# A change to a kernel

A Trainium2 kernel in raw Bass. Each change is traced through the code before it is run; then its result is given, and at the end why.

## The inputs

From the reference program:

~~~python
kernel_name = 'mk_metaformer_d1_conv_nhwc256_r4_46091d'
~~~

The reference program's inputs, by name, type and shape:

~~~text
x: float32 [16, 56, 56, 64]
L0_conv_W_qkv: float32 [64, 192]
L0_conv_W_proj: float32 [64, 64]
L0_conv_b_proj: float32 [64]
L0_conv_W_k: float32 [64, 64]
L0_conv_W_gt: float32 [64, 64]
L0_ffn_gate_w: float32 [64, 8]
L0_ffn_gate_b: float32 [8]
L0_ffn_w1: float32 [8, 64, 256]
L0_ffn_b1: float32 [8, 256]
L0_ffn_w2: float32 [8, 256, 64]
L0_ffn_b2: float32 [8, 64]
~~~

## The kernel

This version passes the check below. Parts that the changes do not touch are left out, as marked.

~~~python
from contextlib import ExitStack
import concourse.bass as bass
from concourse import mybir
F32 = mybir.dt.float32
BF16 = mybir.dt.bfloat16
I32 = mybir.dt.int32
U32 = mybir.dt.uint32
ALU = mybir.AluOpType
ACT = mybir.ActivationFunctionType
AX = mybir.AxisListType.X
B, N, C = 16, 3136, 64
TP = 112
# ... lines 13 to 20 left out
H, HD = 8, C // 8
# ... lines 22 to 24 left out
MP = QP * QT
SC = MP // 3
E, F = 8, 256
CAP = -(-5 * B * N // (4 * E))
XG, XU = 10, 5
XROWS = TP * XG
XC = CAP // XROWS
# ... lines 32 to 35 left out
PARTS = 3
# ... lines 37 to 41 left out
FMAX = 3.4028234e38
assert NT * TP == N and NS * TP == ND and MP == MN + 1 and XC * XROWS == CAP and XG == 2 * XU and CLEAR * B * TP == DUMP
class Chain:
    def __init__(self, eng, sem):
        self.eng, self.sem, self.n = eng, sem, 0
    def then(self, ins):
        self.n += 1
        ins.then_inc(self.sem, 1)
        self.eng.wait_ge(self.sem, self.n)
    def after(self, ins, behind):
        self.n += 1
        ins.then_inc(self.sem, 1)
        if self.n > behind:
            self.eng.wait_ge(self.sem, self.n - behind)
    def all(self):
        if self.n:
            self.eng.wait_ge(self.sem, self.n)
    def clear(self):
        self.eng.sem_clear(self.sem)
# ... lines 61 to 63 left out
def tensors(nc, ctx):
    def sb(name, shape, dt=F32):
        return ctx.enter_context(nc.sbuf_tensor(name, shape, dt))
    def ps(name, shape, dt=F32):
        return ctx.enter_context(nc.psum_tensor(name, shape, dt))
    def sem(name):
        return ctx.enter_context(nc.semaphore(name))
    return sb, ps, sem
def over(ap, shape):
    return ap.to_broadcast(shape)
def constants(nc, k, d):
    with ExitStack() as ctx:
        sb, ps, sem = tensors(nc, ctx)
        loaded, made, zeroed, turned = (sem(x) for x in ("c_loaded", "c_made", "c_zeroed", "c_turned"))
        k.spent = (loaded, made, zeroed, turned)
# ... lines 79 to 82 left out
        def _(sp):
            n = 0
            for dst, src in ((k.wk[0:C, :], d.wk), (k.wk[C:2 * C, :], d.wk), (raw[:, :], d.wk),
                             (k.wgt[:, :], d.wgt), (k.wqkv[:, :], d.wqkv),
                             (k.wproj[0:C, :], d.wproj), (k.wproj[C:C + 1, :], d.bproj.unsqueeze(0)),
                             (k.wgate[0:C, :], d.wgate), (k.wgate[C:C + 1, :], d.bgate.unsqueeze(0))):
                sp.dma_start(dst, src).then_inc(loaded, 16)
                n += 16
            sp.wait_ge(loaded, n)
        @block.vector
        def _(dve):
# ... lines 94 to 99 left out
            dve.wait_ge(turned, 1)
            dve.tensor_copy(k.wkT[:, :], ptr[:, :]).then_inc(zeroed, 1)
        @block.tensor
        def _(pe):
            pe.wait_ge(loaded, 16 * 9)
            pe.wait_ge(made, 4)
            pe.transpose(ptr[:, :], raw[:, :], k.ident[0:C, 0:C]).then_inc(turned, 1)
        @block.gpsimd
        def _(pool):
# ... lines 109 to 115 left out
            pool.affine_select(out=k.lower[:, :], in_=k.lower[:, :], compare_op=ALU.is_gt, fill=0.0,
# ... lines 117 to 141 left out
def rank(nc, k, d):
    with ExitStack() as ctx:
        sb, ps, sem = tensors(nc, ctx)
# ... lines 145 to 166 left out
        (x_in, centred, squared, varied, rooted, normed, summed, meaned, gated, gtb_made, weighted,
         maxed, max_turned, max_one, max_all, sum_one, sum_all, probbed, prob_turned, prob_out,
         prob_stored, prob_in, indexed, compared, added, taken, started, blanked, cleared) = (sem("r_" + x) for x in (
             "x_in", "centred", "squared", "varied", "rooted", "normed", "summed", "meaned", "gated",
# ... lines 171 to 173 left out
        scattered = [sem(f"r_scattered{u}") for u in range(2)]
# ... lines 175 to 188 left out
        def _(sp):
            sp.dma_start(xt[:, :, :], tokens(0)).then_inc(x_in, 16)
            for used in k.spent:
                sp.sem_clear(used)
            def body(i, u, first, more):
                b = 2 * i + u
                if more:
                    sp.wait_ge(centred, b + 1)
                    sp.dma_start(xt[:, :, :], tokens(b + 1)).then_inc(x_in, 16)
# ... lines 198 to 215 left out
        def _(pe):
# ... lines 217 to 257 left out
            for part in parts:
                part(0, 0)
# ... lines 260 to 278 left out
        def _(dve):
# ... lines 280 to 283 left out
            def centre(b, u):
                dve.wait_ge(x_in, 16 * b + 16)
                link.then(dve.tensor_reduce(s1, xt[:, :, :], AX, ALU.add))
                link.then(dve.tensor_scalar(mean, s1, 1.0 / C, None, ALU.mult))
                dve.tensor_tensor(xc[:, :, :], xt[:, :, :], mean.unsqueeze(2).to_broadcast([TP, NT, C]),
# ... lines 289 to 293 left out
            def norm(b, u):
# ... lines 295 to 297 left out
                dve.tensor_tensor(xls[u][:, :, :], xc[:, :, :], rs.unsqueeze(2).to_broadcast([TP, NT, C]),
# ... lines 299 to 305 left out
            def score(b, u):
                dve.wait_ge(weighted, b + 1)
                dve.wait_ge(normed, b + 1)
                link.then(dve.tensor_tensor(sq[:, :, :], xls[u][:, :, :], pw[:, :].unsqueeze(1).to_broadcast([TP, NT, C]), ALU.mult))
# ... lines 310 to 338 left out
            def body(i, u, first, more):
# ... lines 340 to 342 left out
                for j in range(NT):
# ... lines 344 to 346 left out
                    more_ = dve.tensor_scalar(greater[j % MARKS][:, at:N], bc[:, at:N], rk[:, j:j + 1], None, ALU.is_gt,
# ... lines 348 to 350 left out
                    else:
                        link.after(more_, 1)
                    link.after(dve.scalar_tensor_tensor(out=junk[j % 2][:, :], in0=bc[:, at:to], scalar=rk[:, j:j + 1],
                                                        in1=k.lower[:, :], op0=ALU.is_equal, op1=ALU.mult,
# ... lines 355 to 370 left out
            for part in parts:
                part(0, 0)
            batches(dve, body)
def count_ahead(dve, link, k, values, own, cnt, junk, tiles):
    n = tiles * TP
    for j in range(tiles):
        at, to = j * TP, (j + 1) * TP
        if j:
            link.after(dve.tensor_scalar(junk[0][:, 0:at], values[:, 0:at], own[:, j:j + 1], None, ALU.is_ge, ALU.add,
                                         accum_out=cnt[:, 0, j:j + 1]), 1)
        link.after(dve.tensor_scalar(junk[1][:, at:n], values[:, at:n], own[:, j:j + 1], None, ALU.is_gt, ALU.add,
                                     accum_out=cnt[:, 1, j:j + 1]), 1)
        link.after(dve.scalar_tensor_tensor(out=junk[2][:, 0:TP], in0=values[:, at:to], scalar=own[:, j:j + 1],
                                            in1=k.lower[:, :], op0=ALU.is_equal, op1=ALU.mult,
# ... lines 385 to 392 left out
def merge(nc, k, d):
    with ExitStack() as ctx:
        sb, ps, sem = tensors(nc, ctx)
# ... lines 396 to 422 left out
        (rows_in, rows_turned, rows_T, k_made, k_out, k_sq, n2_made, rooted, metric, a_turned, a_out, b_out, simmed,
         sim_out, sim_used, maxed, mx_turned, mx_out, mx_stored, mx_in, onehot, segmented, seg_out,
         merged, m_turned, unmerged, xm_out, qk_made, qk_out, tok_made, tok_out, stored, gram, bdiag,
         guessed, varied, devved, free, src_copied, ready, cut, left) = (sem("m_" + x) for x in (
# ... lines 427 to 627 left out
        def _(dve):
# ... lines 629 to 655 left out
            def body(b, first):
# ... lines 657 to 661 left out
                dve.tensor_tensor(kq[:, :, :].rearrange("p i (h c) -> p (i h) c", h=2),
                                  kk[:, :, :].rearrange("p i (h c) -> p (i h) c", h=2),
                                  nrm[:, 2, :].unsqueeze(2).to_broadcast([TP, 2 * NS, C]), ALU.mult).then_inc(metric, 1)
# ... lines 665 to 681 left out
                link.then(dve.tensor_scalar(mg, rho, float(R_MERGE), None, ALU.is_lt))
                link.then(dve.tensor_scalar(rp, rho, float(R_MERGE), None, ALU.subtract))
                for i in range(NS):
                    dve.tensor_scalar(om[:, i, :], k.iota[0:TP, :], at[:, i:i + 1], mg[:, i:i + 1], ALU.is_equal, ALU.mult)
                    last = dve.tensor_scalar(um[:, i, :], k.iota[0:TP, 0:NU], rp[:, i:i + 1], None, ALU.is_equal)
# ... lines 687 to 699 left out
                dve.tensor_tensor(seg[:, :, 0:C], seg[:, :, 0:C], rc.unsqueeze(2).to_broadcast([TP, NS, C]),
# ... lines 701 to 710 left out
HP = PARTS * HD
# ... lines 712 to 734 left out
R_AT, PEAK_AT, FLAG_AT = 1104, 1280, 1408
# ... lines 736 to 739 left out
def attend(nc, k, d):
    with ExitStack() as ctx:
        sb, ps, sem = tensors(nc, ctx)
# ... lines 743 to 777 left out
        (scored, evacuated, aimed, windowed, flagged, flag_sum, settled, masked, act_masked, filled, exped, valued, o_out,
         folded, normed, peaked, peak_turned, peak_cut, peak_stored, o_stored) = (sem("a_" + x) for x in (
# ... lines 780 to 782 left out
        counted = [sem(f"a_counted{r}") for r in range(COUNTS)]
        s_in, t_in = ([sem(f"a_{x}{p}") for p in range(2)] for x in ("s_in", "t_in"))
# ... lines 785 to 801 left out
        def _(sp):
            def operands(h, q_, k_, signal):
                for i in range(PARTS):
                    sp.dma_start(k_[i * HP:(i + 1) * HP, :], d.kT[bass.ds(h * HP, HP), :]).then_inc(signal, 16)
                    part = d.qT[bass.ds(h * HP + i * HD, HD), :].unsqueeze(0).to_broadcast([PARTS, HD, MP])
                    sp.dma_start(q_[i * HP:(i + 1) * HP, :], part).then_inc(signal, 16)
# ... lines 808 to 832 left out
        def _(pe):
# ... lines 834 to 899 left out
            def step(s, p, old, last, late, now, ahead):
# ... lines 901 to 921 left out
                for t in range(QT):
                    if ahead:
                        score(s, p, o, t, now, late, last)
                    elif last and t == 0:
# ... lines 926 to 930 left out
        def _(act):
# ... lines 932 to 942 left out
            def count(r, out, s_, t, at, total):
                act.activation(out[:, :], s_[:, t, :], ACT.Sign, bias=at[:, t:t + 1], scale=-1.0,
                               accum_out=total[:, t:t + 1]).then_inc(counted[r], 1)
            def step(s, p, old, last, late, now, ahead):
                o = 1 - p
                i = 0
                for n in range(3 * QT):
# ... lines 950 to 954 left out
                    if late and n == 2 * QT:
                        wait(act, flagged, 2 * s - 1)
                        for m in range(OWN, QT):
                            if m == OWN or m % CT == 0:
                                wait(act, filled, SLOTS * (s - 2) + PER * (m // CT + 1))
                            act.activation(drops[:, m, 0:MN], sc[o][:, m, :], ACT.Relu, bias=raw[:, m:m + 1],
# ... lines 961 to 970 left out
                    elif QT <= n < 2 * QT and now:
# ... lines 972 to 975 left out
                    elif n >= 2 * QT and ahead:
# ... lines 977 to 984 left out
        def _(dve):
# ... lines 986 to 1002 left out
            def nearest(t, behind):
                dve.wait_ge(k.chain, link.n - behind)
                for g in range(QUARTERS):
# ... lines 1006 to 1008 left out
                    else:
                        link.after(mx, 9)
            def order():
                link.all()
                for t in range(QT):
                    link.after(dve.max(cand[:, t, 0:WIN], near[:, t, :, :].rearrange("p g w -> p (g w)")), QT - 1)
                for t in range(QT):
                    link.after(dve.match_replace(rest[:, t, :], cand[:, t, 0:WIN],
                                                 near[:, t, :, :].rearrange("p g w -> p (g w)"), LOWEST), QT - 1)
                for t in range(QT):
                    link.after(dve.max(cand[:, t, WIN:2 * WIN], rest[:, t, :]), QT - 1)
            def search(l, o):
                half, tie, dist, ends, odd, odder, far = (tmp[:, i, :] for i in range(7))
                link.after(dve.tensor_scalar(half, last_sums[o][:, :], 0.5, TOPK - MN / 2, ALU.mult, ALU.add), 9)
                link.after(dve.tensor_reduce(ends, near[:, :, :, WIN - 1], AX, ALU.max), 9)
                link.then(dve.scalar_tensor_tensor(out=reach[:, :], in0=te[o][:, :], scalar=-1.0, in1=te[o][:, :], op0=ALU.mult, op1=ALU.max))
                link.after(dve.tensor_scalar(reach[:, :], reach[:, :], -LEAST, 1.98, ALU.add, ALU.min), 9)
                link.all()
                link.after(dve.tensor_scalar(tie, cand[:, :, 0], 0.0, 0.5, ALU.is_ge, ALU.mult), 9)
                link.then(dve.tensor_scalar(odd, cand[:, :, 1], 0.0, None, ALU.is_ge))
                link.then(dve.tensor_tensor(dist, half, tie, ALU.add))
                link.then(dve.tensor_tensor(pick[:, :, :], k.slot[:, :, :], dist.unsqueeze(2).to_broadcast([QP, QT, 2 * WIN]),
                                            ALU.is_equal))
                link.then(dve.tensor_tensor(pick[:, :, :], pick[:, :, :], cand[:, :, :], ALU.mult))
                link.then(dve.tensor_reduce(kth[:, :], pick[:, :, :], AX, ALU.add))
                link.after(dve.tensor_tensor(raw[:, :], te[o][:, :], kth[:, :], ALU.add), 9)
                link.after(dve.scalar_tensor_tensor(out=odder, in0=kth[:, :], scalar=0.0, in1=odd, op0=ALU.is_ge, op1=ALU.add), 9)
                link.after(dve.scalar_tensor_tensor(out=far, in0=kth[:, :], scalar=-2.0, in1=reach[:, :], op0=ALU.mult, op1=ALU.is_ge), 9)
                link.then(dve.tensor_tensor(ends, ends, kth[:, :], ALU.is_gt))
# ... lines 1038 to 1041 left out
            def repair(l, o, t):
# ... lines 1043 to 1048 left out
                link.then(dve.match_replace(turn[0], top, turn[1], -FMAX))
                link.clear()
                with dve.Fori(0, ((TOPK - 1) // WIN - 1) // 2):
                    for i in range(2):
                        link.then(dve.max(top, turn[i]))
                        link.then(dve.match_replace(turn[1 - i], top, turn[i], -FMAX))
                    link.clear()
                link.then(dve.max(top, turn[0]))
                link.then(dve.tensor_scalar(out, row, cand[:, 0, (TOPK - 1) % WIN:(TOPK - 1) % WIN + 1], None, ALU.is_lt))
# ... lines 1058 to 1066 left out
            def normalise(s, p):
# ... lines 1068 to 1073 left out
                dve.tensor_tensor(osb[:, :, q * HD:(q + 1) * HD], r[:, :, 0:HD],
                                  rows[:, :].unsqueeze(2).to_broadcast([QP, QT, HD]), ALU.mult).then_inc(normed, 1)
            def split_peak(s):
                wait(dve, peak_turned, s + 1)
                wait(dve, peak_stored, 16 * s)
                turned = psS[0:QT, PEAK_AT:PEAK_AT + QP]
                link.then(dve.tensor_scalar(cut[:, 0, :], turned, -1.0, None, ALU.mult))
                dve.scalar_tensor_tensor(out=cut[:, 1, :], in0=turned, scalar=-1.0, in1=cut[:, 0, :], op0=ALU.mult,
                                         op1=ALU.subtract).then_inc(peak_cut, 1)
            def step(s, p, old, last, late, now, ahead):
# ... lines 1084 to 1110 left out
                if late:
                    for t in range(OWN):
                        if t % CT == 0:
                            wait(dve, filled, SLOTS * (l - 1) + PER * (t // CT + 1))
                        dve.tensor_scalar(drops[:, t, 0:MN], sc[o][:, t, :], raw[:, t:t + 1], None, ALU.is_lt).then_inc(masked, 1)
# ... lines 1116 to 1155 left out
def project(nc, k, d):
    with ExitStack() as ctx:
        sb, ps, sem = tensors(nc, ctx)
# ... lines 1159 to 1173 left out
        (idx_made, y_turned, y_out, projected, added, squared, varied, rooted, normed, t_turned, t_out,
         logits, shifted, exped, hot, counted, placed, row_made) = (sem("p_" + x) for x in (
             "idx_made", "y_turned", "y_out", "projected", "added", "squared", "varied", "rooted", "normed",
             "t_turned", "t_out", "logits", "shifted", "exped", "hot", "counted", "placed", "row_made"))
        src_in, dst_put, src_put, y_in, x_in, sent, stored = ([sem(f"p_{x}{u}") for u in range(2)] for x in (
            "src_in", "dst_put", "src_put", "y_in", "x_in", "sent", "stored"))
# ... lines 1180 to 1192 left out
        def _(sp):
            def load(i, u):
# ... lines 1195 to 1197 left out
                sp.dma_start(xts[u][:, :, :], d.x[bass.ds(b * N, N), :].rearrange("(j p) c -> p j c", p=TP)).then_inc(x_in[u], 16)
# ... lines 1199 to 1213 left out
        def _(pool):
# ... lines 1215 to 1229 left out
            def body(i, u, first, more):
# ... lines 1231 to 1240 left out
                for j in range(NT):
                    pool.indirect_dma_start(out=d.xbuf, out_offset=bass.IndirectOffsetOnAxis(ap=sis[u][:, j:j + 1], axis=0),
                                            in_=tw[u][:, j, :], in_offset=None).then_inc(sent[u], 16)
# ... lines 1244 to 1247 left out
            for u in range(2):
                pool.wait_ge(sent[u], 16 * NT * (B // 2))
        @block.tensor
        def _(pe):
            def turn(src_, turned, out, b):
                for q in range(NJ):
# ... lines 1254 to 1258 left out
                    mm.then_inc(turned, 1)
# ... lines 1260 to 1300 left out
        def _(dve):
# ... lines 1302 to 1308 left out
            def per_token(x, w):
                return x.unsqueeze(2).to_broadcast([TP, NT, w])
# ... lines 1311 to 1316 left out
            def body(i, u, first, more):
                b = 2 * i + u
                xt, x2, t, si = xts[u], tw[u][:, :, C:2 * C], tw[u][:, :, 0:C], sis[u]
                if not first:
                    dve.wait_ge(stored[u], 16 * i)
                    dve.wait_ge(sent[u], 16 * NT * i)
                dve.wait_ge(projected, b + 1)
                dve.wait_ge(x_in[u], 16 * i + 16)
                for g in range(4):
                    j0, j1 = g * PB, min(NT, (g + 1) * PB)
                    link.after(dve.tensor_tensor(tw[u][:, j0:j1, C:2 * C], psP[:, g, 0:(j1 - j0) * C].rearrange("p (j c) -> p j c", c=C),
                                                 xt[:, j0:j1, :], ALU.add), 9)
                link.all()
                if more:
                    indices(i + 1, u)
                link.then(dve.tensor_reduce(s1, x2, AX, ALU.add))
                link.then(dve.tensor_scalar(mean, s1, 1.0 / C, None, ALU.mult))
                dve.tensor_tensor(t, x2, per_token(mean, C), ALU.subtract).then_inc(added, 1)
                dve.wait_ge(squared, b + 1)
                link.then(dve.tensor_reduce(s1, sq[:, :, :], AX, ALU.add))
                dve.tensor_scalar(ve, s1, 1.0 / C, 1e-5, ALU.mult, ALU.add).then_inc(varied, 1)
                dve.wait_ge(rooted, b + 1)
                newton(dve, link, rs, ve, root, r0, nt_)
                dve.tensor_tensor(t, t, per_token(rs, C), ALU.mult).then_inc(normed, 1)
                dve.wait_ge(logits, b + 1)
                pl = psL[:, 0:NT * E].rearrange("p (j e) -> p j e", e=E)
                link.then(dve.tensor_reduce(lm, pl, AX, ALU.max))
                dve.tensor_tensor(lg[:, :, :], pl, per_token(lm, E), ALU.subtract).then_inc(shifted, 1)
                dve.wait_ge(exped, b + 1)
                link.then(dve.tensor_reduce(es, pe_[:, :, :], AX, ALU.add))
                link.then(dve.reciprocal(er, es))
                link.then(dve.tensor_tensor(eq[:, :, :], pe_[:, :, :], per_token(er, E), ALU.mult))
                link.then(dve.tensor_reduce(prb, eq[:, :, :], AX, ALU.max))
                link.then(dve.tensor_tensor(pf[:, :, :], eq[:, :, :], per_token(prb, E), ALU.is_equal))
                link.then(dve.tensor_tensor(pf[:, :, :], pf[:, :, :], k.down[:, :, :], ALU.mult))
                link.then(dve.tensor_reduce(dm, pf[:, :, :], AX, ALU.max))
                dve.tensor_tensor(oh[:, :, :], k.down[:, :, :], per_token(dm, E), ALU.is_equal).then_inc(hot, 1)
                dve.wait_ge(counted, b + 1)
                tot = psC[:, 256:256 + NT * E].rearrange("p (j e) -> p e j", e=E)
                link.after(dve.tensor_copy(step_[:, :, 1:NT], tot[:, :, 0:NT - 1]), 9)
                link.then(dve.tensor_copy(step_[:, :, 0], k.base[:, :]))
                link.then(dve.tensor_tensor_scan(run[:, :, :].rearrange("p e j -> p (e j)"),
                                                 k.keepst[:, :, :].rearrange("p e j -> p (e j)"),
                                                 step_[:, :, :].rearrange("p e j -> p (e j)"), 0.0, ALU.mult, ALU.add))
                link.then(dve.tensor_tensor(k.base[:, :], run[:, :, NT - 1], tot[:, :, NT - 1], ALU.add))
                link.then(dve.tensor_tensor(pf[:, :, :], psC[:, 0:NT * E].rearrange("p (j e) -> p j e", e=E),
                                            run[:, :, :].rearrange("p e j -> p j e"), ALU.add))
                link.then(dve.tensor_tensor(pf[:, :, :], pf[:, :, :], oh[:, :, :], ALU.mult))
                link.then(dve.tensor_reduce(pos, pf[:, :, :], AX, ALU.add))
                link.then(dve.tensor_tensor(of[:, :, :], oh[:, :, :], k.ecap[:, :, :], ALU.mult))
                link.then(dve.tensor_reduce(ec, of[:, :, :], AX, ALU.add))
                link.then(dve.tensor_scalar(kept, pos, float(CAP), None, ALU.is_le))
                link.then(dve.tensor_scalar(gp, pos, float(CAP), -1.0, ALU.min, ALU.add))
                link.then(dve.tensor_tensor(gx, gp, ec, ALU.add))
                link.after(dve.tensor_copy(tw[u][:, :, 2 * C + 1], prb), 9)
                link.then(dve.tensor_scalar(dump, k.tok[:, :], k.doff[0:TP, :], None, ALU.add))
                link.after(dve.tensor_scalar(tw[u][:, :, 2 * C], dump, -float(DUMP), None, ALU.add), 9)
                link.then(dve.tensor_tensor(df, gx, dump, ALU.subtract))
                link.then(dve.tensor_tensor(df, df, kept, ALU.mult))
                link.then(dve.tensor_tensor(df, df, dump, ALU.add))
                dve.tensor_copy(si[:, :], df).then_inc(placed, 1)
                link.then(dve.tensor_scalar(k.doff[:, :], k.doff[:, :], float(N), None, ALU.add))
                dve.wait_ge(placed, b + 1)
                apart(dve, k)
                link.clear()
            batches(dve, body)
def experts(nc, k, d):
    with ExitStack() as ctx:
        sb, ps, sem = tensors(nc, ctx)
        CHUNKS_ALL = E * XC
        UNITS = CHUNKS_ALL * XU
        G2 = 2 * TP
        w1 = sb("e_w1", [2 * C, E, F])
        w2 = sb("e_w2", [128, E, F // 128, C])
        b1 = sb("e_b1", [128, E, F // 128])
        b2 = sb("e_b2", [TP, E, C])
        xg = [sb(f"e_xg{i}", [TP, XG, XW]) for i in range(3)]
        xT = [sb(f"e_xT{u}", [2 * C, TP]) for u in range(2)]
        hT = [sb(f"e_hT{u}", [128, 2, G2]) for u in range(2)]
        v, lim, lim2 = (sb(x, [TP, XG, C]) for x in ("e_v", "e_lim", "e_lim2"))
        fin = sb("e_fin", [TP, XG, C], I32)
        ids = [sb(f"e_ids{u}", [TP, XG], U32) for u in range(2)]
        yo = [sb(f"e_yo{u}", [TP, XG, C]) for u in range(2)]
# ... lines 1400 to 1407 stand in the diff
        @block.sync
        def _(sp):
            def load(c):
                if c >= 3:
                    sp.wait_ge(finished, c - 2)
                sp.dma_start(xg[c % 3][:, :, :].rearrange("p r c -> p (r c)"),
                             d.xbuf[c * XROWS:(c + 1) * XROWS, :].rearrange("(p r) c -> p (r c)", p=TP)).then_inc(x_in[c % 3], 16)
            for h in range(2):
                sp.dma_start(w1[h * C:(h + 1) * C, :, :], d.w1.rearrange("e c f -> c e f")).then_inc(loaded, 16)
            sp.dma_start(b1[:, :, :], d.b1.rearrange("e (c p) -> p e c", p=128), allow_slow_non_contiguous=True).then_inc(loaded, 16)
            sp.dma_start(w2[:, :, :, :], d.w2.rearrange("e (c p) n -> p e c n", p=128)).then_inc(loaded, 16)
            sp.dma_start(b2[:, :, :].rearrange("p e n -> p (e n)"),
                         d.b2.rearrange("(a e) n -> a (e n)", a=1).partition_broadcast(TP)).then_inc(loaded, 16)
            for c in range(CHUNKS_ALL):
                load(c)
        @block.tensor
        def _(pe):
            def turn(m):
                c, u = divmod(m, XU)
                if u == 0:
                    pe.wait_ge(x_in[c % 3], 16 * (c // 3 + 1))
                if m >= 2:
                    pe.wait_ge(x_out, m - 1)
                for h in range(2):
                    mm = pe.matmul(psX[m % 2][h * C:(h + 1) * C, 0:TP], xg[c % 3][:, 2 * u + h, 0:C], k.ident[0:TP, 0:TP],
                                   start=True, stop=True)
                mm.then_inc(turned, 1)
            def hidden(m):
# ... lines 1436 to 1442 stand in the diff
                                       w1[h * C:(h + 1) * C, e, c * 128:(c + 1) * 128], xT[m % 2][h * C:(h + 1) * C, :],
                                       start=True, stop=True)
                mm.then_inc(hid, 1)
# ... lines 1446 to 1452 stand in the diff
                        pe.wait_ge(y_taken, half - 1)
                    for i in range(2):
                        mm = pe.matmul(psY[half % 2][:, at * C:(at + 1) * C], hT[m % 2][:, i, g * TP:(g + 1) * TP],
                                       w2[:, e, i, :], start=i == 0, stop=i == 1)
                mm.then_inc(outed, 1)
            pe.wait_ge(loaded, 16 * 5)
            for m in range(-2, UNITS):
                if m + 2 < UNITS:
                    turn(m + 2)
                if 0 <= m + 1 < UNITS:
                    hidden(m + 1)
                if m >= 0:
                    outputs(m)
        @block.scalar
        def _(act):
            def take(m):
                act.wait_ge(turned, m + 1)
                if m >= 2:
                    act.wait_ge(hid, m - 1)
                act.activation(xT[m % 2][:, :], psX[m % 2][:, 0:TP], ACT.Copy).then_inc(x_out, 1)
            def rectify(m):
                e = m // (XU * XC)
# ... lines 1475 to 1483 stand in the diff
                if m + 1 < UNITS:
                    take(m + 1)
                rectify(m)
        @block.vector
# ... lines 1488 to 1515 stand in the diff
                pool.wait_ge(finished, c + 1)
                for q in range(XG):
                    pool.indirect_dma_start(out=d.out, out_offset=bass.IndirectOffsetOnAxis(ap=ids[c % 2][:, q:q + 1], axis=0),
                                            in_=yo[c % 2][:, q, :], in_offset=None, bounds_check=B * N - 1,
                                            oob_is_err=False).then_inc(sent[c % 2], 16)
            for u in range(2):
                pool.wait_ge(sent[u], 16 * XG * (CHUNKS_ALL // 2))
def launch_program(nc, d, upto=9, debug=None):
    with ExitStack() as ctx:
        sb, ps, sem = tensors(nc, ctx)
        k = type("Kept", (), {})()
        k.started, k.passed, k.chain = sem("started"), sem("passed"), sem("chain")
        k.ident = sb("ident", [128, 128])
        k.ones = sb("ones", [128, 128])
        k.lower = sb("lower", [TP, TP])
        k.upto = sb("upto", [TP, TP])
        k.iota = sb("iota", [128, ND])
        k.tok = sb("tok", [TP, NT])
        k.down = sb("down", [TP, NT, E])
        k.ecap = sb("ecap", [TP, NT, E])
        k.slot = sb("slot", [QP, QT, 2 * WIN])
        k.keepst = sb("keepst", [TP, E, NT])
        k.pad = sb("pad", [QP, QT])
        k.bd = sb("bd", [C, H, HD])
        k.wk = sb("wk", [2 * C, C])
        k.wkT = sb("wkT", [C, C])
        k.wgt = sb("wgt", [C, C])
        k.wqkv = sb("wqkv", [C, 3 * C])
        k.wproj = sb("wproj", [C + 1, C])
        k.wgate = sb("wgate", [C + 1, E])
        k.boff = sb("boff", [128, 1])
        k.goff = sb("goff", [128, 1])
        k.base = sb("base", [TP, E])
        k.doff = sb("doff", [128, 1])
        k.ranks = sb("ranks", [TP, B * NT], U32)
        k.gidx = sb("gidx", [TP, B * NS], U32)
        k.stat = sb("stat", [QP, B * H, 2, QT])
        d.xs = nc.dram_tensor("xs", [B * N, C], F32).ap()
        d.pr = nc.dram_tensor("pr", [B * NT, TP], F32).ap()
        d.mx = nc.dram_tensor("mx", [B * NS, TP], F32).ap()
        d.qT = nc.dram_tensor("qT", [B * PARTS * C, MP], BF16).ap()
        d.kT = nc.dram_tensor("kT", [B * PARTS * C, MP], BF16).ap()
        d.v = nc.dram_tensor("v", [B * H, QP, QT * HD], F32).ap()
        d.o = nc.dram_tensor("o", [B * MP, C], F32).ap()
        d.peak = nc.dram_tensor("peak", [2 * B * H, MP], BF16).ap()
        d.xbuf = nc.dram_tensor("xbuf", [DUMP + B * N, XW], F32).ap()
        stages = [constants, rank, merge, attend, project, experts][:upto]
        for stage in stages:
            stage(nc, k, d)
        if debug:
            debug(nc, k, d)
INPUTS = ["x", "L0_conv_W_qkv", "L0_conv_W_proj", "L0_conv_b_proj", "L0_conv_W_k", "L0_conv_W_gt",
          "L0_ffn_gate_w", "L0_ffn_gate_b", "L0_ffn_w1", "L0_ffn_b1", "L0_ffn_w2", "L0_ffn_b2"]
NAMES = ["x", "wqkv", "wproj", "bproj", "wk", "wgt", "wgate", "bgate", "w1", "b1", "w2", "b2"]
def kernel(**inputs):
    import numpy as np
    import concourse.bacc as bacc
    from concourse import mybir as mb
    from concourse.bass_utils import run_bass_kernel_spmd
    nc = bacc.Bacc("TRN2", target_bir_lowering=False, num_devices=1)
    arrays, d = {}, type("Dram", (), {})()
    for name, short in zip(INPUTS, NAMES):
        a = np.ascontiguousarray(np.asarray(inputs[name]))
        if name == "x":
            a = a.reshape(B * N, C)
        arrays[f"in_{name}"] = a
        ap = nc.dram_tensor(f"in_{name}", a.shape, mb.dt.from_np(a.dtype), kind="ExternalInput").ap()
        d.__dict__[short] = ap
    d.out = nc.dram_tensor("out", (B * N, C), mb.dt.float32, kind="ExternalOutput").ap()
    launch_program(nc, d)
    r = run_bass_kernel_spmd(nc, [arrays], core_ids=[0])
    return r.results[0]["out"].reshape(B, 56, 56, C)
~~~

## The check

Each version is built for the chip and then run in the instruction-level simulator with its race detector on. The run must end, and the outputs must be finite and agree with the reference within bounds. A version can fail by a data race, a semaphore race, a deadlock, NaN or inf, wrong values, a read of memory that it has not written, or a refusal by the build. The simulator fills memory that was never written with NaN and refuses most reads of bytes that still belong to an earlier tile. The race detector takes semaphore waits and drains, with what follows from them, as order. Queue order serves between TensorE's matmuls and transposes, except in the row-tile case below; on another engine it does not order a compute instruction's write after an earlier compute instruction's read, whatever the distance. It also counts as data races, when nothing orders them, two engines on one PSUM bank and 32-partition quadrant, reads included; two matmuls from different row tiles of one tiling mode into one bank and quadrant; and two Pool instructions in which different Q7 cores both read or both write the same 16 partitions, the cores being counted from each operand's start partition. A wait on an engine's compute instruction covers its earlier compute instructions. Most reads of SBUF or PSUM bytes last written under another tensor's name are refused, padding included.

## Change 1, to the kernel above

~~~diff
--- before.py
+++ after.py
@@ -1400,8 +1400,8 @@
         psX = [ps(f"e_psX{u}", [2 * C, 512]) for u in range(2)]
         psH = [ps(f"e_psH{u}", [128, 2, 512]) for u in range(2)]
         psY = [ps(f"e_psY{i}", [TP, 512]) for i in range(2)]
-        loaded, turned, x_out, hid, relud, outed, y_taken, finished = (sem("e_" + x) for x in (
-            "loaded", "turned", "x_out", "hid", "relud", "outed", "y_taken", "finished"))
+        loaded, turned, x_out, hid, relu0, relu1, outed, y_taken, finished = (sem("e_" + x) for x in (
+            "loaded", "turned", "x_out", "hid", "relu0", "relu1", "outed", "y_taken", "finished"))
         x_in = [sem(f"e_x_in{i}") for i in range(3)]
         sent = [sem(f"e_sent{u}") for u in range(2)]
         block = ctx.enter_context(nc.Block())
@@ -1436,7 +1436,8 @@
                 e = m // (XU * XC)
                 pe.wait_ge(x_out, m + 1)
                 if m >= 2:
-                    pe.wait_ge(relud, 2 * (m - 1))
+                    pe.wait_ge(relu0, m - 1)
+                    pe.wait_ge(relu1, m - 1)
                 for c in range(2):
                     for h in range(2):
                         mm = pe.matmul(psH[m % 2][:, h, c * TP:(c + 1) * TP],
@@ -1446,7 +1447,8 @@
             def outputs(m):
                 c, u = divmod(m, XU)
                 e = c // XC
-                pe.wait_ge(relud, 2 * (m + 1))
+                pe.wait_ge(relu0, m + 1)
+                pe.wait_ge(relu1, m + 1)
                 for g in range(2):
                     half, at = divmod(XG * c + 2 * u + g, XU)
                     if at == 0 and half >= 2:
@@ -1475,9 +1477,8 @@
                 act.wait_ge(hid, m + 1)
                 if m >= 2:
                     act.wait_ge(outed, m - 1)
-                for c in range(2):
-                    act.activation(hT[m % 2][:, c, :].rearrange("p (h n) -> p h n", h=2),
-                                   psH[m % 2][:, :, c * TP:(c + 1) * TP], ACT.Relu, bias=b1[:, e, c:c + 1]).then_inc(relud, 1)
+                act.activation(hT[m % 2][:, 0, :].rearrange("p (h n) -> p h n", h=2), psH[m % 2][:, :, 0:TP], ACT.Relu,
+                               bias=b1[:, e, 0:1]).then_inc(relu0, 1)
             act.wait_ge(loaded, 16 * 5)
             take(0)
             for m in range(UNITS):
@@ -1488,28 +1489,44 @@
         def _(dve):
             link = Chain(dve, k.chain)
             dve.wait_ge(loaded, 16 * 5)
-            flat = "p j c -> p (j c)"
-            for c in range(CHUNKS_ALL):
+            def rectify(m):
+                e = m // (XU * XC)
+                dve.wait_ge(hid, m + 1)
+                if m >= 2:
+                    dve.wait_ge(outed, m - 1)
+                dve.tensor_scalar(hT[m % 2][:, 1, :].rearrange("p (h n) -> p h n", h=2), psH[m % 2][:, :, TP:2 * TP], b1[:, e, 1:2], 0.0, ALU.add,
+                                  ALU.max).then_inc(relu1, 1)
+            def finish(c, part):
                 e, x, y = c // XC, xg[c % 3], yo[c % 2]
                 bias = b2[:, e, :].unsqueeze(1).to_broadcast([TP, XU, C])
-                for g in range(2):
-                    dve.wait_ge(outed, XU * c + (XU + 1) // 2 if g == 0 else XU * (c + 1))
-                    dve.tensor_tensor(v[:, g * XU:(g + 1) * XU, :],
-                                      psY[g][:, 0:XU * C].rearrange("p (j c) -> p j c", c=C), bias,
-                                      ALU.add).then_inc(y_taken, 1)
-                if c >= 2:
-                    dve.wait_ge(sent[c % 2], 16 * XG * (c // 2))
-                dve.wait_ge(x_in[c % 3], 16 * (c // 3 + 1))
-                link.after(dve.tensor_copy(ids[c % 2][:, :], x[:, :, 2 * C]), 9)
-                dve.wait_ge(y_taken, 2 * c + 2)
-                link.then(dve.tensor_tensor(v[:, :, :], v[:, :, :], x[:, :, 2 * C + 1].unsqueeze(2).to_broadcast([TP, XG, C]),
-                                            ALU.mult))
-                link.after(dve.tensor_scalar(lim[:, :, :], v[:, :, :], FMAX, 1e4, ALU.is_gt, ALU.mult), 9)
-                link.after(dve.tensor_scalar(lim2[:, :, :], v[:, :, :], -FMAX, -1e4, ALU.is_lt, ALU.mult), 9)
-                link.after(dve.tensor_scalar(fin[:, :, :], v[:, :, :], 0.0, 0.0, ALU.mult, ALU.is_equal), 1)
-                link.after(dve.tensor_tensor(lim[:, :, :], lim[:, :, :], lim2[:, :, :], ALU.add), 0)
-                link.then(dve.copy_predicated(lim[:, :, :], fin[:, :, :], v[:, :, :]))
-                dve.tensor_tensor(y[:, :, :], lim[:, :, :], x[:, :, C:2 * C], ALU.add).then_inc(finished, 1)
+                if part == 0:
+                    for g in range(2):
+                        dve.wait_ge(outed, XU * c + (XU + 1) // 2 if g == 0 else XU * (c + 1))
+                        dve.tensor_tensor(v[:, g * XU:(g + 1) * XU, :],
+                                          psY[g][:, 0:XU * C].rearrange("p (j c) -> p j c", c=C), bias,
+                                          ALU.add).then_inc(y_taken, 1)
+                elif part == 1:
+                    if c >= 2:
+                        dve.wait_ge(sent[c % 2], 16 * XG * (c // 2))
+                    dve.wait_ge(x_in[c % 3], 16 * (c // 3 + 1))
+                    link.after(dve.tensor_copy(ids[c % 2][:, :], x[:, :, 2 * C]), 9)
+                    dve.wait_ge(y_taken, 2 * c + 2)
+                    link.then(dve.tensor_tensor(v[:, :, :], v[:, :, :], x[:, :, 2 * C + 1].unsqueeze(2).to_broadcast([TP, XG, C]),
+                                                ALU.mult))
+                elif part == 2:
+                    link.after(dve.tensor_scalar(lim[:, :, :], v[:, :, :], FMAX, 1e4, ALU.is_gt, ALU.mult), 9)
+                    link.after(dve.tensor_scalar(lim2[:, :, :], v[:, :, :], -FMAX, -1e4, ALU.is_lt, ALU.mult), 9)
+                elif part == 3:
+                    link.after(dve.tensor_scalar(fin[:, :, :], v[:, :, :], 0.0, 0.0, ALU.mult, ALU.is_equal), 1)
+                    link.after(dve.tensor_tensor(lim[:, :, :], lim[:, :, :], lim2[:, :, :], ALU.add), 0)
+                else:
+                    link.then(dve.copy_predicated(lim[:, :, :], fin[:, :, :], v[:, :, :]))
+                    dve.tensor_tensor(y[:, :, :], lim[:, :, :], x[:, :, C:2 * C], ALU.add).then_inc(finished, 1)
+            for m in range(UNITS + XU + 1):
+                if m < UNITS:
+                    rectify(m)
+                if m > XU:
+                    finish((m - 1) // XU - 1, (m - 1) % XU)
         @block.gpsimd
         def _(pool):
             for c in range(CHUNKS_ALL):
~~~

### Trace

1. Hunks in order.
 - Semaphore list: `relud` is replaced by `relu0` and `relu1`.
 - PE `hidden`: `relud >= 2(m-1)` becomes `relu0 >= m-1` and `relu1 >= m-1`; this guards `psH[m % 2]`.
 - PE `outputs`: `relud >= 2(m+1)` becomes two waits for `m+1`; this guards `hT[m % 2]`.
 - ACT `rectify`: only column block 0 remains, writing `hT[m % 2][:, 0, :]` from `psH[m % 2][:, :, 0:TP]`.
 - DVE: a new `rectify` writes `hT[m % 2][:, 1, :]` from `psH[m % 2][:, :, TP:2 * TP]`. The chunk tail becomes `finish(c, part)`, spread over a loop of `UNITS + XU + 1` trips.

2. Constants. CAP = 250880/32 = 7840, XROWS = 112·10 = 1120, XC = 7, CHUNKS_ALL = 56, UNITS = 280. The DVE loop runs m = 0..285. The first `finish` comes at m = 6, giving (0, 0); m = 10 gives (0, 4); m = 11 gives (1, 0); m = 285 gives 284//5-1 = 55 and 284%5 = 4. Every chunk gets each of its five parts once, in order.

3. Semaphore counts. `relu0` is incremented once per unit by ACT and `relu1` once per unit by DVE. `outputs(0)` needs 1 and 1, `hidden(2)` needs 1 and 1, and `outputs(279)` needs 280 and 280. Each semaphore has a single incrementing engine, so different increments cannot meet a wait in place of each other. `outputs(m)` therefore reads both halves of `hT` after both are written.

4. Can DVE's new place in the loop deadlock with `y_taken`? PE issues `hidden(m+1)` before `outputs(m)`. At `outputs(5)`, chunk 1, u = 0, g = 0: half = 2, at = 0, and it waits for `y_taken >= 1`. DVE supplies that in `finish(0, 0)` on trip 6, after `rectify(6)`. `rectify(6)` needs `hid >= 7`, which is `hidden(6)`, issued before `outputs(5)`, and `outed >= 5`, which is `outputs(4)`. `hidden(6)` needs both relu counts at 5 and `x_out >= 7`; `take(6)` is issued on ACT's trip m = 5 before `rectify(5)`. `finish(0, 0)` then needs `outed >= 3` and 5, both already reached. No cycle here. A middle trip, `outputs(10)` with half 4, needs `y_taken >= 3`, from `finish(1, 0)` on trip 11 after `rectify(11)`; `hidden(11)` precedes `outputs(10)`. The last trips 280..285 have no rectify and only wait on completed units.

5. Do `finish` parts still order the DVE buffers? Part 0 writes `v`; part 1 waits `y_taken >= 2c+2` before multiplying. `link.then` in part 1 waits for that multiply. Part 3's `after(..., 1)` and `after(..., 0)` cover `lim2` and `fin`. Part 4's `then` completes `copy_predicated` before `y` is computed, and before the next part 0 overwrites `v`. The `y` instruction reads `lim`, which the next chunk's part 2 rewrites; part 1's `link.then` wait lies between and covers earlier DVE instructions. These uses are ordered.

6. `hT` reuse. DVE's `rectify(m)` waits `outed >= m-1`, so `outputs(m-2)` has finished reading `hT[m % 2]`. ACT carries the same wait. The two engines write disjoint column blocks, c = 0 and c = 1 of the middle dimension, so their SBUF writes do not overlap.

7. Operand legality. The DVE instruction has one PSUM tensor input of fp32, an SBUF pointer scalar `b1[:, e, 1:2]`, and immediate 0.0; it adds then takes the maximum with zero, which matches ReLU of the biased value. `b1` is loaded before, by `dve.wait_ge(loaded, 16 * 5)`. Nothing illegal shows.

8. PSUM banks. `psH[u]` is [128, 2, 512] fp32, so each h is 512·4 = 2048 bytes, one whole bank. ACT reads columns 0..111 of both banks, while DVE reads columns 112..223 of the same two banks, each over all 128 partitions. The columns are disjoint, but the banks and all four quadrants coincide. The Trainium skill's PSUM page states that ScalarE and VectorE reads of one bank and quadrant collide even when the columns are disjoint, and that guarding must go by bank and quadrant.

9. Does any wait order the two reads? For m = 0, ACT does `act.wait_ge(hid, m + 1)`, that is hid ≥ 1, and DVE does `dve.wait_ge(hid, m + 1)`, the same value. Neither waits on `relu0` or `relu1`. The only waits on those are in PE. ACT issues `take(1)` before `rectify(0)`, which delays it in time but is no edge to DVE. For m = 2 both also wait `outed >= 1`: this orders each after both engines' unit-0 reads, through `outputs(0)`, but not against each other. For m = 279 the same pair is `hid >= 280` and `outed >= 278`. The two reads stay unordered on every one of 280 trips.

10. The previous code had both column blocks read by ACT, so one engine held the bank. PE's rewriting of `psH[m % 2]` in `hidden(m+2)` still waits for both relus, so PE is not part of this conflict. The `psY` reads keep their `outed` and `y_taken` guards.

11. Weighing: counts, progress, operands and buffer reuse all close. The remaining fault is the ACT and DVE pair on both banks of `psH[0]`, met at unit 0, with no path of waits in either direction. The race detector counts it as a data race, reads included, whatever the schedule. The forecast is a data race by PSUM bank conflict.

Verdict before the run: it fails with a data race (chance of passing: 3 in 100).

### Result

The version failed with a data race.

~~~text
PsumBankConflict: PSUM bank conflict (core 0): Activation READ(e_psH0) and the earlier DVE READ(e_psH0) both use PSUM bank 2, partitions 0-31, and nothing orders them: the earlier instruction is DVE instruction #20443 and engine Activation is only synchronized with DVE instructions through #20442.
Prior Instruction I-26884 : DVE TensorScalarPtr wait:S[e_hid]>=1 out=[dt.float32@e_hT0_set+224:[[448, 128], [1, 224]]] in=[dt.float32@e_psH0_set+112:[[1024, 128], [512, 2], [1, 112]], dt.float32@e_b1_set+1:[[16, 128], [1, 1]], 0] op0=AluOpType.add reverse0=False op1=AluOpType.max reverse1=False apply_transpose=False is_tensor_scalar_addr=False is_scalar_tensor_tensor=False is_tensor_tensor_scan=False negate_second_output=False  update:S[e_relu1]++1
Current Instruction I-25209 : ACT Activation wait:S[e_hid]>=1 out=[dt.float32@e_hT0_set:[[448, 128], [1, 224]]] in=[dt.float32@e_psH0_set:[[1024, 128], [512, 2], [1, 112]], dt.float32@e_b1_set:[[16, 128], [1, 1]], 1, 0] func=ActivationFunctionType.Relu  update:S[e_relu0]++1
~~~

## Trying a fix

Steps 8 and 9 found this: Activation I-25209 and DVE I-26884 (#20443) both read bank 2 of `e_psH0`, each behind only `e_hid>=1`. A repair must order the pair; a DVE wait on `relu0` does so and keeps the split ReLU and bank layout.

~~~diff
--- before.py
+++ after.py
@@ -1495,4 +1495,5 @@
                 if m >= 2:
                     dve.wait_ge(outed, m - 1)
+                dve.wait_ge(relu0, m + 1)
                 dve.tensor_scalar(hT[m % 2][:, 1, :].rearrange("p (h n) -> p h n", h=2), psH[m % 2][:, :, TP:2 * TP], b1[:, e, 1:2], 0.0, ALU.add,
                                   ALU.max).then_inc(relu1, 1)
~~~

ACT increments `relu0` once per unit, so `m + 1` places the DVE read after ACT's unit-m read; ACT's next read of that buffer follows `hidden(m+2)`, which waits for `relu1`. The new risk is a cycle. At `outputs(5)`, ACT's unit 6 needs `turn(7)`, `hidden(6)` and `outputs(4)`, all issued earlier, so DVE reaches `finish(0, 0)`. No new memory is needed; a hidden race in the deferred tail remains a small risk. Chance of passing: 93 in 100.

The patched version passed the check.

The run confirms that with DVE waiting on `relu0` the whole check passes, the deferred `finish` parts included; the patched version was not run on a chip. The patch cures the fault: ACT's read of a unit now completes before DVE's begins. It gives up their overlap within one unit, while ACT may work on the next unit in the other `psH` buffer. The try says that a repair must order the pair, which is too strict: each `h` of `psH[m % 2]` is a bank of its own, so ACT on `h = 0` and DVE on `h = 1`, each with both column blocks, would also keep the two reads apart.

## Why change 1 failed

The deciding rule, from the Trainium skill's PSUM page and applied by the message, is that two engines must be ordered per bank and quadrant, reads and disjoint columns included. Before the change, ACT alone read both column blocks.

A run on a chip would be harmed whenever the reads overlap in time: the page measured ScalarE and VectorE reads colliding on 20/20 executes, mostly with wrong data. This kernel on a chip: not run.

The trace in hindsight. The forecast before the run was right, and steps 8 and 9 decided it; both hold. The last sentence of step 4 is too narrow: trip 282, which is `finish(55, 1)`, also waits on `sent[1]` and `x_in[1]`, which DMAs raise, though this closes no cycle. The recount agrees: CAP 7840, XC 7, UNITS 280, trips 0..285, `finish` from (0, 0) at m = 6 to (55, 4) at m = 285. The doubts closed in steps 4 to 6 about deadlock and buffer reuse are not tested by a run stopped at the first race; the patched version keeps the DVE loop and its `finish` parts, adds one wait per unit, and completes the check.

To carry over. When PSUM evacuation is split between ScalarE and VectorE, check that each engine's slice falls in a different bank or 32-partition quadrant, or that a wait orders the two; disjoint columns of one bank do not separate them, even when both only read.
